# A change to a kernel

A Trainium2 kernel in raw Bass. Each change is traced through the code before it is run; then its result is given, and at the end why.

## The inputs

From the reference program:

~~~python
kernel_name = 'mk_vit_tower_cls_d1_tok_img256_r4_722f26'
~~~

The reference program's inputs, by name, type and shape:

~~~text
x: float32 [4, 64, 128, 64]
cls_tok: float32 [1, 1, 64]
L0_tok_W: float32 [64, 1152]
L0_attn_Wq: float32 [64, 64]
L0_attn_bq: float32 [64]
L0_attn_Wk: float32 [64, 64]
L0_attn_bk: float32 [64]
L0_attn_Wv: float32 [64, 64]
L0_attn_bv: float32 [64]
L0_attn_beta: float32 [2]
L0_ffn_Wg: float32 [64, 8]
L0_ffn_bg: float32 [8]
L0_ffn_W1: float32 [8, 64, 256]
L0_ffn_b1: float32 [8, 256]
L0_ffn_W2: float32 [8, 256, 64]
L0_ffn_b2: float32 [8, 64]
~~~

## The kernel

This version passes the check below. Parts that the changes do not touch are left out, as marked.

~~~python
from contextlib import ExitStack
import numpy as np
import concourse.bass as bass
from concourse import mybir
F32 = mybir.dt.float32
F16 = mybir.dt.float16
ALU = mybir.AluOpType
ACT = mybir.ActivationFunctionType
AX_X = mybir.AxisListType.X
B, C, T, V = 4, 64, 128, 64
PATCH, STRIDE = 16, 8
NP = T // STRIDE
NBLK = NP + 1
NF = 2 * (PATCH // 2 + 1)
D = 64
SEQ = V * NP
TILES = SEQ // 128
ALL = B * TILES + 1
CLS = B * SEQ
COLS = CLS + B
E, H = 8, 256
HT = E * H // 128
EPS = 1e-5
WSCALE = 64.0
# ... lines 25 to 31 left out
def build(nc, x, cls_tok, wf, wqk, wv, beta, wg, bg, w1, b1, w2, b2,
          dft, ident, qtab, ktab, negmask, before, sel, out):
    ctx = ExitStack()
    with ctx:
        def sb(name, shape, dt=F32):
            return ctx.enter_context(nc.sbuf_tensor(name, shape, dt))
        def sem(name):
            return ctx.enter_context(nc.semaphore(name))
# ... lines 40 to 43 left out
        AD, AE = ALL * D, ALL * E * E
        P32 = later(4 * SEQ, 2 * SEQ).rearrange("p (r n) -> p r n", r=2)
        Phi, Plo = (later(2 * SEQ * k, 2 * SEQ).bitcast(F16).rearrange("p (r n) -> p r n", r=4) for k in range(2))
        hid = later(0, 4 * SEQ).rearrange("p (r n) -> p r n", r=4)
        wspread = later(4 * SEQ, 2 * SEQ).rearrange("p (r n) -> p r n", r=2)
        own = 6 * SEQ
        normed2 = later(own, AD).rearrange("p (t d) -> p t d", d=D)
# ... lines 51 to 53 left out
        esum = later(own + 2 * AD + 2 * AE, SEQ)
        eterm = later(own + 2 * AD + 2 * AE + SEQ, SEQ)
        ident32 = sb("ident32", [128, 128])
        ident16 = sb("ident16", [128, 128], F16)
        wf_sb = sb("wf_sb", [OG * NF, OGROUPS, 128])
        dft_sb = sb("dft_sb", [OG * NF, OG * PATCH])
        G = sb("G", [128, 4, 2, 64])
# ... lines 61 to 66 stand in the diff
        squares = sb("squares", [128, TILES, D])
        normed = sb("normed", [128, TILES, 2, D])
        stats = sb("stats", [128, 5, TILES])
        half = sb("half", [128, TILES])
        xT = sb("xT", [D + 1, SEQ])
        QA = sb("QA", [128, COLS], F16)
# ... lines 73 to 78 stand in the diff
        Vh = sb("Vh", [128, B * TILES, D + 1], F16)
        Vl = sb("Vl", [128, B * TILES, D + 1], F16)
        Vc = sb("Vc", [1, D + 1])
        Pc = sb("Pc", [1, SEQ])
        Pz32 = sb("Pz32", [128, B * TILES])
        Pzh = sb("Pzh", [128, B * 33], F16)
        Pzl = sb("Pzl", [128, B * 33], F16)
        Pzc = sb("Pzc", [1, B])
        mpart = sb("mpart", [128, TILES, 3])
        mneg = sb("mneg", [128, TILES], F16)
# ... lines 89 to 95 stand in the diff
        w2_sb = sb("w2_sb", [128, HT, D])
        b1_sb = sb("b1_sb", [128, HT])
        wT = w1f[:, :].bitcast(F16)
        b2f = sb("b2f", [128, D])
        B2A = sb("B2A", [128, D], F16)
        B2B = sb("B2B", [128, D], F16)
        sel_sb = sb("sel_sb", [128, E // 2, 128], F16)
        wgf = sb("wgf", [128, E])
        GA = sb("GA", [128, E], F16)
        GB = sb("GB", [128, E], F16)
        bg_sb = sb("bg_sb", [128, E])
        before_sb = sb("before_sb", [128, E * E])
        logits = sb("logits", [128, ALL, E])
        rank = sb("rank", [128, ALL, E])
        top = sb("top", [128, ALL])
# ... lines 111 to 117 left out
        ps = ctx.enter_context(nc.psum_tensor("ps", [128, 8, 512], F32))
        def banks(first, count=1):
            return ps[:, first:first + count, :].rearrange("p b n -> p (b n)")
# ... lines 121 to 131 left out
        ones_set = sem("ones_set")
# ... lines 133 to 143 left out
        tok_done = sem("tok_done")
# ... lines 145 to 171 left out
        plo_done = sem("plo_done")
        hi_used = sem("hi_used")
# ... lines 174 to 180 stand in the diff
        cq_scored = sem("cq_scored")
        cq_exp = sem("cq_exp")
# ... lines 183 to 200 left out
        wT_hi = sem("wT_hi")
        wT_lo = sem("wT_lo")
# ... lines 203 to 208 stand in the diff
        term_ready = sem("term_ready")
        sum_ready = sem("sum_ready")
# ... lines 211 to 217 left out
        PART_RING, P_RING, SCORE_RING = 4, 2, 2
# ... lines 219 to 221 left out
        PAIRS = E // 2
# ... lines 223 to 233 left out
        N2 = B + 1
        LAST_SIDE = ("class scores", "T0", "T1", "T2", "G0", "class sums")
        FIRST_SIDE = ("W0", "T3", "W1", "G1", "hidden", "W2", "W3", "W4")
        EARLY = {2: "T4"}
        def tile_at(x):
            return 2 * (2 * (x // 4) + x % 2) + x % 4 // 2
# ... lines 240 to 245 left out
        def _(sp):
            for b in range(B):
# ... lines 248 to 253 left out
                if b >= 1:
                    sp.wait_ge(x_landed[b - 1], 64)
                    sp.sem_inc(x_ready, 1)
            sp.wait_ge(x_landed[B - 1], 64)
            sp.sem_inc(x_ready, 1)
            for b in range(B):
                sp.dma_start(KA[64:128, b * SEQ:(b + 1) * SEQ], ktab[:, 0:SEQ]).then_inc(ktab_landed, 16)
            sp.dma_start(KA[64:128, CLS:COLS], ktab[:, SEQ:SEQ + B]).then_inc(ktab_landed, 16)
# ... lines 262 to 264 left out
            sp.dma_start(w2_sb[:, :, :], w2.rearrange("e (j p) d -> p (e j) d", p=128)).then_inc(ffn_w_landed, 16)
# ... lines 266 to 274 left out
            with sp.Fori(0, B) as b:
                sp.wait_ge(tokens_done, b + 1)
                sp.dma_start(out[bass.ds(b, 1), 1:SEQ + 1, :].rearrange("a (i p) d -> p (a i) d", p=128),
                             h_tok[:, bass.ds(b * TILES, TILES), :]).then_inc(stored, 16)
            sp.wait_ge(stored, 16 * (B + 1))
        @block.scalar
        def _(act):
# ... lines 282 to 291 left out
            def square(k, rows, tiles):
                act.wait_ge(ln_centred, k + 1)
                nc.scalar.activation(squares[0:rows, 0:tiles, :], centred[0:rows, 0:tiles, :], ACT.Square).then_inc(ln_squared, 1)
            def copy_parts(b, first):
                act.wait_ge(emb_done, b + 1)
                if not first:
                    act.wait_ge(tok_done, b)
                for a in range(2):
                    rows = slice(64 * a, 64 * a + 64)
                    by_patch = banks(0, 3)[rows, V * a:V * (a + NP)].rearrange("p (n v) -> p v n", v=V)
                    nc.scalar.activation(parts[rows, :].rearrange("p (v n) -> p v n", n=NP), by_patch, ACT.Copy).then_inc(parts_copied, 1)
            def project_hi(k, cols, n):
                act.wait_ge(qk_done, k + 1)
                nc.scalar.activation(QB[0:64, cols], banks(6, 2)[0:64, 0:n], ACT.Copy, scale=QSCALE).then_inc(q_hi, 1)
                nc.scalar.activation(KB[64:128, cols], banks(6, 2)[64:128, 0:n], ACT.Copy).then_inc(k_hi, 1)
            square(0, B, 1)
            copy_parts(0, True)
            project_hi(0, slice(CLS, COLS), B)
# ... lines 310 to 320 stand in the diff
            nc.scalar.activation(B2A[:, :], b2f[:, :], ACT.Copy).then_inc(b2_hi, 1)
            def row_of_maxima(b):
                for k in range(2):
                    act.wait_ge(side_full[k], side(b, 10, k))
                    nc.scalar.activation(QA[64:65, bass.ds(b * SEQ + 512 * k, 512)], ps[64:65, 6 + k, :],
                                         ACT.Copy).then_inc(side_free[k], 1)
            def exponentials(b, last=False):
                for t in range(TILES):
                    act.wait_ge(score_done, b * TILES + t + 1)
                    act.wait_ge(hi_used, b * TILES + t + 1)
                    nc.scalar.activation(Phi[:, t % PART_RING, :], banks(2 * (t % 2), 2), ACT.Exp).then_inc(phi_done, 1)
# ... lines 332 to 338 stand in the diff
                    if t == 1 and not (isinstance(b, int) and b == 0):
                        square(N2 + b - 1, 128, TILES)
                    if last and 1 <= t <= len(LAST_SIDE):
                        beside(LAST_SIDE[t - 1])
            def beside(what):
                if what == "class scores":
                    act.wait_ge(consts_set, 3)
                    act.wait_ge(cq_scored, 1)
                    nc.scalar.activation(Pz32[:, :], ps[:, 6, 0:B * TILES], ACT.Exp).then_inc(cq_exp, 1)
                    nc.scalar.activation(diagonal(Pzh), ps[:, 6, 0:B * TILES].rearrange("p (b t) -> p b t", b=B), ACT.Exp).then_inc(cq_exp, 1)
                    nc.scalar.activation(Pzc[:, :], ps[0:1, 6, B * TILES:B * TILES + B], ACT.Exp).then_inc(cq_exp, 1)
                elif what[0] == "T":
                    c = int(what[1])
                    act.wait_ge(n2_T, c + 1)
                    nc.scalar.activation(FA[0:64, tokens_of(c)], banks(6, 2)[0:64, 0:128 * tile_count(c)], ACT.Copy).then_inc(f_hi, 1)
                elif what == "G1":
                    gate_exponentials(1)
                elif what[0] == "W":
                    c = int(what[1])
                    act.wait_ge(wT_cleared, 1)
                    act.wait_ge(wT_done, c + 1)
                    nc.scalar.activation(wT[0:64, wT_cols(c)], banks(6, 2)[0:64, 0:wT_count(c)], ACT.Copy).then_inc(wT_hi, 1)
                elif what == "hidden":
                    act.wait_ge(hcls_biased, 1)
                    nc.scalar.activation(hcls[:, :, :], hcls[:, :, :], ACT.Gelu).then_inc(hcls_gelu, 1)
# ... lines 364 to 367 left out
            act.sem_inc(exp_done, SCORE_RING)
# ... lines 369 to 371 left out
            with act.Fori(1, B - 1) as b:
                exponentials(b)
                row_of_maxima(b + 1)
# ... lines 375 to 393 stand in the diff
                    if u % 2 == 1:
                        p = u // 2
# ... lines 396 to 412 stand in the diff
        def _(dve):
            nc.vector.memset(h_tok[:, B * TILES, :], 0.0).then_inc(clstok_cleared, 1)
# ... lines 415 to 417 left out
            nc.vector.tensor_tensor(fold[:, :], ident32[:, 0:D], ident32[:, D:2 * D], ALU.add).then_inc(ident16_set, 1)
            nc.vector.memset(xT[D:D + 1, :], 1.0).then_inc(ones_set, 1)
            nc.vector.memset(QA[64:96, :], 0.0).then_inc(ones_set, 1)
            nc.vector.memset(Vh[:, :, D:D + 1], 1.0).then_inc(ones_set, 1)
            nc.vector.memset(Vl[:, :, D:D + 1], 0.0).then_inc(ones_set, 1)
            nc.vector.memset(Vc[:, D:D + 1], 1.0).then_inc(ones_set, 1)
            dve.wait_ge(emb_w_summed, 1)
            for k in range(-(-OGROUPS // OBANK)):
                o = OG * OBANK * k
                m = min(OG * OBANK, 64 - o)
                for h in range(2):
                    rows = slice(64 * h, 64 * h + 64)
# ... lines 430 to 432 left out
            nc.vector.tensor_scalar(qtab_sb[96:128, :], qtab_sb[96:128, :], qcol[96:128, 0:1], None, ALU.mult).then_inc(qaug_scaled, 1)
# ... lines 434 to 436 left out
            nc.vector.scalar_tensor_tensor(QA[96:128, 0:SEQ], qhi[96:128, 0:SEQ], qcol[96:128, 1:2],
                                           qtab_sb[96:128, 0:SEQ], ALU.mult, ALU.add).then_inc(qaug_ready, 1)
            nc.vector.scalar_tensor_tensor(QA[96:128, CLS:COLS], qhi[96:128, SEQ:SEQ + B], qcol[96:128, 1:2],
                                           qtab_sb[96:128, SEQ:SEQ + B], ALU.mult, ALU.add).then_inc(qaug_ready, 1)
            dve.wait_ge(qaug_ready, 1)
            for b in range(1, B):
                nc.vector.tensor_copy(QA[96:128, b * SEQ:(b + 1) * SEQ], QA[96:128, 0:SEQ]).then_inc(qaug_ready, 1)
            def spread(a, shape):
                return a.unsqueeze(2).broadcast_to(shape)
            def norm_centre(k, src, rows, tiles):
                r, s = slice(0, rows), slice(0, tiles)
                nc.vector.tensor_reduce(stats[r, 0, s], src, AX_X, ALU.add).then_inc(ln_sum, 1)
                dve.wait_ge(ln_sum, k + 1)
                nc.vector.tensor_scalar(stats[r, 1, s], stats[r, 0, s], 1.0 / D, None, ALU.mult).then_inc(ln_mean, 1)
                dve.wait_ge(ln_mean, k + 1)
                nc.vector.tensor_tensor(centred[r, s, :], src, spread(stats[r, 1, s], [rows, tiles, D]), ALU.subtract).then_inc(ln_centred, 1)
            def norm_variance(k, rows, tiles):
                r, s = slice(0, rows), slice(0, tiles)
                dve.wait_ge(ln_squared, k + 1)
                nc.vector.tensor_reduce(stats[r, 2, s], squares[r, s, :], AX_X, ALU.add).then_inc(ln_sumsq, 1)
                dve.wait_ge(ln_sumsq, k + 1)
                nc.vector.tensor_scalar(stats[r, 3, s], stats[r, 2, s], 1.0 / D, EPS, ALU.mult, ALU.add).then_inc(ln_var, 1)
            def norm_scale(k, rows, tiles, to=None):
                r, s = slice(0, rows), slice(0, tiles)
                dve.wait_ge(ln_rstd, k + 1)
                nc.vector.tensor_tensor(normed[r, s, 0, :] if to is None else to, centred[r, s, :], spread(stats[r, 4, s], [rows, tiles, D]), ALU.mult).then_inc(ln_done, 1)
            def take_transposed(k, n):
                dve.wait_ge(norm_T, k + 1)
                nc.vector.tensor_copy(xT[0:D, 0:n], banks(4, 2)[0:D, 0:n]).then_inc(xT_copied, 1)
            def project_lo(k, cols, n):
                dve.wait_ge(q_hi, k + 1)
                nc.vector.tensor_copy(QA[0:64, cols], QB[0:64, cols]).then_inc(hi_again, 1)
                nc.vector.scalar_tensor_tensor(QB[64:128, cols], banks(6, 2)[0:64, 0:n], QSCALE, QB[0:64, cols],
                                               ALU.mult, ALU.subtract).then_inc(q_lo, 1)
                dve.wait_ge(k_hi, k + 1)
                nc.vector.tensor_copy(KA[0:64, cols], KB[64:128, cols]).then_inc(hi_again, 1)
                nc.vector.tensor_tensor(KB[0:64, cols], banks(6, 2)[64:128, 0:n], KB[64:128, cols], ALU.subtract).then_inc(k_lo, 1)
            def take_values(k, tiles):
                dve.wait_ge(v_done, k + 1)
                values = ps[:, 4, :].rearrange("p (t d) -> p t d", d=D)
                nc.vector.tensor_copy(Vh[:, tiles, 0:D], values).then_inc(v_hi, 1)
                dve.wait_ge(v_hi, k + 1)
                nc.vector.tensor_tensor(Vl[:, tiles, 0:D], values, Vh[:, tiles, 0:D], ALU.subtract).then_inc(v_copied, 1)
            def take_tokens(b):
                dve.wait_ge(tok_done, b + 1)
# ... lines 482 to 486 left out
            for free in (v_copied, q_lo, k_lo):
                dve.sem_inc(free, 1)
            dve.wait_ge(cls_landed, 16)
            norm_centre(0, h_tok[0:B, B * TILES:ALL, :], B, 1)
            norm_variance(0, B, 1)
            norm_scale(0, B, 1)
            take_transposed(0, B)
            project_lo(0, slice(CLS, COLS), B)
            dve.wait_ge(v_done, 1)
            nc.vector.tensor_copy(Vc[:, 0:D], ps[0:1, 4, 0:D]).then_inc(v_copied, 1)
            dve.sem_inc(v_hi, 1)
            take_tokens(0)
            norm_variance(1, 128, TILES)
# ... lines 500 to 510 stand in the diff
            def class_maxima(b):
                if not (isinstance(b, int) and b == 0):
# ... lines 513 to 519 left out
            def tile_maxima(b, first, last):
                for i in range(first, last):
# ... lines 522 to 524 left out
            def all_maxima(b):
# ... lines 526 to 528 left out
                nc.vector.tensor_reduce(QA[64:65, bass.ds(CLS + b, 1)], mcls[:, 0:3], AX_X, ALU.max, negate=True).then_inc(mcls_ready, 1)
            def second_centre(c):
                apart(dve)
                dve.wait_ge(attn_added, c + 2)
                norm_centre(N2 + c, h_tok[:, bass.ds(c * TILES, TILES), :], 128, TILES)
            def second_scale(c):
# ... lines 535 to 541 stand in the diff
                r = rden[:, :].rearrange("p (a i) -> p a i", a=2).unsqueeze(3).broadcast_to([128, 2, 4, D])
                nc.vector.tensor_tensor(attn[:, :, :].rearrange("p (a i) d -> p a i d", a=2), sums[:, :, :, 0:D], r, ALU.mult).then_inc(acc_free, 1)
            def norm_low(c):
                dve.wait_ge(f_hi, c + 1)
                nc.vector.tensor_tensor(FA[64:128, tokens_of(c)], banks(6, 2)[0:64, 0:128 * tile_count(c)],
                                        FA[0:64, tokens_of(c)], ALU.subtract).then_inc(f_lo, 1)
# ... lines 548 to 565 left out
            def gate_weights(q):
# ... lines 567 to 571 left out
                step(q, 9, nc.vector.tensor_reduce(csum[:, 0, s], chosen[:, s, :], AX_X, ALU.add))
                step(q, 10, nc.vector.reciprocal(csum[:, 1, s], csum[:, 0, s]))
                for g in range(2):
                    nc.vector.tensor_tensor(wcur[:, s, g, 0:E], chosen[:, s, :], csum[:, 1, s].unsqueeze(2).broadcast_to([128, n, E]),
                                            ALU.mult).then_inc(w_ready, 1)
            def weights_low(c):
                dve.wait_ge(wT_hi, c + 1)
                nc.vector.tensor_tensor(wT[32:32 + E, wT_cols(c)], banks(6, 2)[32:32 + E, 0:wT_count(c)],
                                        wT[32:32 + E, wT_cols(c)], ALU.subtract).then_inc(wT_lo, 1)
            dve.sem_inc(acc_free, 1)
# ... lines 582 to 584 left out
            dve.wait_ge(w1_hi, 2)
            nc.vector.scalar_tensor_tensor(WB[:, :], w1f[:, 0:E * H], WSCALE, WA[:, :], ALU.mult, ALU.subtract).then_inc(w1_lo, 1)
# ... lines 587 to 592 stand in the diff
            nc.vector.memset(wT[64:128, :], 0.0).then_inc(wT_cleared, 1)
            class_maxima(1)
# ... lines 595 to 597 left out
            with dve.Fori(1, B - 1) as b:
# ... lines 599 to 601 left out
                norm_variance(N2 + b - 1, 128, TILES)
# ... lines 603 to 611 left out
            nc.vector.tensor_tensor(diagonal(Pzl), Pz32[:, :].rearrange("p (b t) -> p b t", b=B), diagonal(Pzh), ALU.subtract).then_inc(cq_split, 1)
# ... lines 613 to 622 left out
            nc.vector.scalar_tensor_tensor(mine, ps[0:B, 7, 0:D], rcls[:, :], mine, ALU.mult, ALU.add).then_inc(cq_added, 1)
            normalise(B - 1)
            second_centre(B - 1)
            gate_weights(0)
            norm_variance(N2 + B - 1, 128, TILES)
# ... lines 628 to 635 stand in the diff
                dve.wait_ge(fold_done, b + 1)
                nc.vector.tensor_tensor(tokens, ps[:, 6, :].rearrange("p (t d) -> p t d", d=D), tokens, ALU.add).then_inc(tokens_done, 1)
            def beside(what):
                if what[0] == "T":
                    norm_low(int(what[1]))
                elif what == "G1":
                    gate_ranks(1)
                    gate_weights(1)
                elif what[0] == "W":
                    weights_low(int(what[1]))
                elif what == "hidden":
# ... lines 647 to 672 stand in the diff
                                    wcur[0:B, B * TILES, 0, 0:E].unsqueeze(2).broadcast_to([B, E, D]), ALU.mult).then_inc(ocls_step, 1)
            nc.vector.tensor_tensor(mine, ps[0:B, 6, 0:D], mine, ALU.add).then_inc(ocls_step, 1)
            dve.wait_ge(ocls_step, 2)
# ... lines 676 to 683 stand in the diff
            nc.gpsimd.memset(half[:, :], -0.5).then_inc(consts_set, 1)
# ... lines 685 to 691 stand in the diff
                nc.gpsimd.tensor_tensor(stats[r, 4, s], stats[r, 3, s], half[r, s], ALU.pow).then_inc(ln_rstd, 1)
            pool.wait_ge(consts_set, 3)
            rstd(0, B, 1)
            with pool.Fori(1, B + 1) as k:
                rstd(k, 128, TILES)
            pool.sem_inc(attn_added, 1)
            def add_attention(b):
                apart(pool)
                pool.wait_ge(acc_free, b + 2)
                tokens = h_tok[:, bass.ds(b * TILES, TILES), :]
                nc.gpsimd.tensor_tensor(tokens, tokens, attn[:, :, :], ALU.add).then_inc(attn_added, 1)
            def low_parts(b, first, last):
                for t in range(first, last):
                    pool.wait_ge(exp_done, b * TILES + t + 1 + SCORE_RING)
                    pool.wait_ge(lo_used, b * TILES + t + 1)
                    nc.gpsimd.tensor_tensor(Plo[:, t % PART_RING, :], P32[:, t % P_RING, :], Phi[:, t % PART_RING, :],
                                            ALU.subtract).then_inc(plo_done, 1)
            pool.sem_inc(plo_done, P_RING)
            low_parts(0, 0, TILES)
            add_attention(0)
            with pool.Fori(1, B) as b:
                low_parts(b, 0, 3)
                rstd(N2 + b - 1, 128, TILES)
                low_parts(b, 3, TILES)
# ... lines 716 to 721 stand in the diff
            for r in range(OGROUPS):
                at = OG * PATCH * (r % OBANK)
                last = nc.tensor.matmul(ps[:, r // OBANK, at:at + OG * PATCH], wf_sb[:, r, :], dft_sb[:, :], start=True, stop=True)
            last.then_inc(emb_w_summed, 1)
            def embed(b, first):
                pe.wait_ge(x_ready, b + 1)
                if not first:
                    pe.wait_ge(parts_copied, 2 * b)
                blocks = xs[:, bass.ds(b * XB, XB)].rearrange("p (j q v) -> p j q v", q=4, v=V)
                for c, j0 in enumerate(range(0, NBLK, 8)):
# ... lines 732 to 736 left out
            def sum_halves(b, first):
                pe.wait_ge(parts_copied, 2 * (b + 1))
                if not first:
                    pe.wait_ge(tok_copied, b)
# ... lines 741 to 752 stand in the diff
                pe.wait_ge(k_lo, k + 1)
                for c in range(0, n, 512):
                    m = min(512, n - c)
                    last = nc.tensor.matmul(ps[:, 6 + c // 512, 0:m], wqk_sb[:, :], xT[:, c:c + m], start=True, stop=True)
                last.then_inc(qk_done, 1)
                for i in range(tiles):
                    last = nc.tensor.matmul(ps[0:rows, 4, D * i:D * i + D], xT[:, i * 128:i * 128 + rows], wv_sb[:, :], start=True, stop=True)
                last.then_inc(v_done, 1)
            pe.wait_ge(emb_w_ready, 6)
            embed(0, True)
# ... lines 763 to 775 stand in the diff
            def own(b, turn, bank):
                before_it = side(b, turn, bank) - 1
                if not (isinstance(before_it, int) and before_it == 0):
                    pe.wait_ge(side_free[bank], before_it)
            def turn(b, n):
                if n == 0:
                    own(b, n, 0)
                    for i in range(TILES):
                        nc.tensor.matmul(ps[:, 6, i:i + 1], QA[:, cols(b, 128 * i, 128)], KA[:, CLS:CLS + 1], start=True, stop=True)
                    nc.tensor.matmul(ps[0:1, 6, TILES:TILES + 1], QA[:, COLS - 1:COLS], KA[:, CLS:CLS + 1],
                                     start=True, stop=True).then_inc(side_full[0], 1)
                elif n == 1:
# ... lines 788 to 820 left out
            def sum_tile(i):
                return ps[:, 4 + i // 4, (D + 1) * (i % 4):(D + 1) * (i % 4 + 1)]
            def values_high(b, t):
# ... lines 824 to 826 left out
                for i in range(TILES):
                    for g, VX in enumerate((Vh, Vl)):
                        last = nc.tensor.matmul(sum_tile(i), Phi[:, t % PART_RING, 128 * i:128 * i + 128], VX[:, bass.ds(b * TILES + t, 1), :],
                                                start=(t == 0 and i % 4 == 0 and g == 0), stop=False, skip_group_check=True)
                last.then_inc(hi_used, 1)
            def values_low(b, t):
# ... lines 833 to 847 stand in the diff
                scores(b, 0)
                scores(b, 1)
            def attend(b, more):
                turn(b, 11)
                for t in range(TILES):
# ... lines 853 to 858 left out
                    if not more and t < len(LAST_SIDE):
                        beside(LAST_SIDE[t])
                    if t + 2 < TILES:
# ... lines 862 to 871 stand in the diff
                    last = nc.tensor.transpose(banks(6, 2)[0:D, 128 * i:128 * i + 128], normed2[:, c * TILES + i, :], ident32[:, :])
                last.then_inc(n2_T, 1)
            def gate(q):
                pe.wait_ge(w1_lo, 2)
                s = GATE_PARTS[q]
                for i in range(s.start, s.stop):
                    for g, W in enumerate((GA, GB)):
                        last = nc.tensor.matmul(ps[:, 6, E * i:E * i + E], FA[:, 128 * i:128 * i + 128], W[:, :], start=(g == 0), stop=(g == 1))
                last.then_inc(gate_done, 1)
            def transposed_weights(c):
                pe.wait_ge(w_ready, 2 if c < B - 1 else 4)
                for i in range(tile_count(c)):
                    last = nc.tensor.transpose(banks(6, 2)[0:64, 128 * i:128 * i + 128],
# ... lines 885 to 897 left out
            def class_sums():
# ... lines 899 to 904 left out
                nc.tensor.matmul(ps[0:B, 7, 0:D + 1], Pzc[:, :], Vc[:, :], start=False, stop=True).then_inc(cq_acc, 1)
            def class_hidden():
                for n in range(HT):
                    for g, W in enumerate((WA, WB)):
                        last = nc.tensor.matmul(ps[:, 6, B * n:B * n + B], W[:, 128 * n:128 * n + 128], FA[:, CLS:COLS], start=(g == 0), stop=(g == 1))
                last.then_inc(hcls_done, 1)
            def taken(what):
                n = int(what[1]) if what[1].isdigit() else 0
                pe.wait_ge(*{"class scores": (cq_exp, 3), "class sums": (cq_added, 1), "hidden": (hcls_biased, 1), "T": (f_lo, n + 1),
                             "G": (gate_step, GATE_STEPS * n + 1), "W": (wT_lo, n + 1), "S": (spread_copied, n + 1)}[what if len(what) > 2 else what[0]])
            held = [None]
            def beside(what):
                if held[0]:
                    taken(held[0])
                held[0] = what
                {"class scores": class_scores, "class sums": class_sums, "hidden": class_hidden,
                 "T": lambda: transposed_norm(int(what[1])), "G": lambda: gate(int(what[1])), "W": lambda: transposed_weights(int(what[1])),
                 "S": lambda: spread_weights(0, int(what[1]))}[what if len(what) > 2 else what[0]]()
# ... lines 923 to 929 stand in the diff
            pe.wait_ge(v_copied, B + 2)
            pe.wait_ge(qaug_ready, B + 1)
# ... lines 932 to 934 left out
            first_scores(0)
            with pe.Fori(0, B - 1) as b:
# ... lines 937 to 961 stand in the diff
                    pe.sem_inc(step_used, 1)
                else:
                    last.then_inc(step_used, 1)
            def spread_weights(b, p):
                for k in range(2):
                    last = nc.tensor.matmul(ps[:, 6 + k, :], sel_sb[:, p, :], wT[:, cols(b, 512 * k, 512)], start=True, stop=True)
                last.then_inc(spread_done, 1)
            def fold_sum(b):
                pe.wait_ge(sum_ready, (b + 1) * (PAIRS - 1))
                for i in range(TILES):
                    to = ps[:, 6, D * i:D * i + D]
                    nc.tensor.matmul(to, esum[:, 128 * i:128 * i + 128], fold[:, :], start=True, stop=False)
# ... lines 974 to 986 stand in the diff
                        p = u // 2
                        if first:
                            beside(f"S{p}")
                        else:
                            if p == 0:
                                pe.wait_ge(tokens_done, b)
                            else:
                                pe.wait_ge(spread_copied, b * PAIRS + p)
                            spread_weights(b, p)
                    outputs(b, u)
                    if first:
                        beside(FIRST_SIDE[u])
                    elif u == 0:
# ... lines 1000 to 1005 stand in the diff
            experts(0, first=True)
# ... lines 1007 to 1009 left out
            for g, W in enumerate((B2A, B2B)):
                nc.tensor.matmul(ps[0:B, 6, 0:D], wT[:, CLS:COLS], W[:, :], start=(g == 0), stop=(g == 1))
            for e in range(E):
                for j in range(2):
# ... lines 1014 to 1021 stand in the diff
    f, p = np.arange(PATCH // 2 + 1)[:, None], np.arange(PATCH)[None, :]
    angle = 2 * np.pi * f * p / PATCH
# ... lines 1024 to 1026 left out
    pos = np.concatenate([np.arange(1, SEQ + 1), np.zeros(B)])
# ... lines 1028 to 1030 left out
    qtab = np.zeros((32, SEQ + B), np.float32)
# ... lines 1032 to 1034 left out
    ktab = np.zeros((64, SEQ + B), np.float16)
    ktab[0] = 1
    ktab[32:44] = np.concatenate([hi, lo, hi])
    before = (np.arange(E)[None, :] < np.arange(E)[:, None]).astype(np.float32).reshape(1, E * E)
# ... lines 1039 to 1074 left out
~~~

## The check

Each version is built for the chip and then run in the instruction-level simulator with its race detector on. The run must end, and the outputs must be finite and agree with the reference within bounds. A version can fail by a data race, a semaphore race, a deadlock, NaN or inf, wrong values, a read of memory that it has not written, or a refusal by the build. The simulator fills memory that was never written with NaN and refuses most reads of bytes that still belong to an earlier tile.

## Change 1, to the kernel above

~~~diff
--- before.py
+++ after.py
@@ -61,6 +61,7 @@
         parts = sb("parts", [128, SEQ])
         fold = sb("fold", [128, D])
         wqk_sb = sb("wqk_sb", [D + 1, 128])
+        W2A, W2B = (parts[:, SEQ // 2 * k:SEQ // 2 * (k + 1)].bitcast(F16).rearrange("p (n d) -> p n d", d=D) for k in range(2))
         wv_sb = sb("wv_sb", [D + 1, D])
         h_tok = sb("h_tok", [128, B * TILES + 1, D])
         centred = sb("centred", [128, TILES, D])
@@ -73,6 +74,7 @@
         QB = sb("QB", [128, COLS], F16)
         KA = sb("KA", [128, COLS], F16)
         KB = sb("KB", [128, COLS], F16)
+        Hh, Hl = (t[:, 0:4 * SEQ].rearrange("p (r n) -> p r n", r=4) for t in (QA, QB))
         qtab_sb = sb("qtab_sb", [128, SEQ + B])
         qhi = sb("qhi", [128, SEQ + B], F16)
         qcol = sb("qcol", [128, 2])
@@ -89,7 +91,7 @@
         mcls = sb("mcls", [1, 4])
         rden = sb("rden", [128, TILES])
         attn = sb("attn", [128, TILES, D])
-        FA = sb("FA", [128, CLS + 512 * 2], F16)
+        FA = sb("FA", [128, CLS + 128], F16)
         w1f = sb("w1f", [128, COLS // 2])
         WA = sb("WA", [128, E * H], F16)
         WB = sb("WB", [128, E * H], F16)
@@ -174,7 +176,6 @@
         lo_used = sem("lo_used")
         v_hi = sem("v_hi")
         cq_split = sem("cq_split")
-        acc_done = sem("acc_done")
         acc_recip = sem("acc_recip")
         acc_free = sem("acc_free")
         attn_added = sem("attn_added")
@@ -203,6 +204,10 @@
         hid_done = sem("hid_done")
         gelu_done = sem("gelu_done")
         step_used = sem("step_used")
+        h_hi = sem("h_hi")
+        h_lo = [sem("h_lo_even"), sem("h_lo_odd")]
+        w2_hi = sem("w2_hi")
+        w2_lo = sem("w2_lo")
         pair_done = sem("pair_done")
         spread_done = sem("spread_done")
         spread_copied = sem("spread_copied")
@@ -310,11 +315,13 @@
             square(1, 128, TILES)
             with act.Fori(0, B - 1) as b:
                 copy_parts(b + 1, False)
+                square(b + 2, 128, TILES)
                 project_hi(b + 1, bass.ds(b * SEQ, SEQ), SEQ)
-                square(b + 2, 128, TILES)
             project_hi(B, slice((B - 1) * SEQ, B * SEQ), SEQ)
             act.wait_ge(ffn_w_landed, 80)
             nc.scalar.activation(WA[:, :], w1f[:, 0:E * H], ACT.Copy, scale=WSCALE).then_inc(w1_hi, 1)
+            act.wait_ge(tok_done, B)
+            nc.scalar.activation(W2A, w2_sb[:, :, :], ACT.Copy, scale=WSCALE).then_inc(w2_hi, 1)
             act.wait_ge(gate_w_landed, 64)
             nc.scalar.activation(GA[:, :], wgf[:, :], ACT.Copy, scale=WSCALE).then_inc(w1_hi, 1)
             act.wait_ge(b2_landed, 32)
@@ -332,7 +339,7 @@
                     act.wait_ge(plo_done, b * TILES + t + 1)
                     nc.scalar.activation(P32[:, t % P_RING, :], banks(2 * (t % 2), 2), ACT.Exp).then_inc(exp_done, 1)
                     if t == 0:
-                        act.wait_ge(acc_done, b + 1)
+                        act.wait_ge(lo_used, b * TILES + PART_RING)
                         for k in range(2):
                             act.wait_ge(side_full[k], side(b, 11, k))
                             nc.scalar.activation(Pc[:, 512 * k:512 * k + 512], ps[0:1, 6 + k, :], ACT.Exp).then_inc(side_free[k], 1)
@@ -375,19 +382,16 @@
             exponentials(B - 1, last=True)
             gate_exponentials(0)
             def gelu(b, x):
-                n = tile_at(x)
+                n = tile_at(x % HT)
                 act.wait_ge(hid_done, b * HT + x + 1)
-                if not (isinstance(b, int) and x < 4):
-                    act.wait_ge(step_used, b * (HT // 2) + x // 2 - 1)
+                if not (isinstance(b, int) and b == 0 and x < 4):
+                    act.wait_ge(h_lo[x % 2], b * (HT // 2) + x // 2 - 1)
                 nc.scalar.activation(hid[:, x % 4, :], banks(2 * (x % 2), 2), ACT.Gelu,
                                      bias=b1_sb[:, n:n + 1], scale=1.0 / WSCALE).then_inc(gelu_done, 1)
-            def experts(b, first=False):
-                if not first:
-                    gelu(b, 0)
-                    gelu(b, 1)
+            def experts(b, first=False, last=False):
                 for u in range(HT // 2):
                     for x in (2 * u + 2, 2 * u + 3):
-                        if x < HT:
+                        if x < HT or not last:
                             gelu(b, x)
                     if first and u in EARLY:
                         beside(EARLY[u])
@@ -396,17 +400,17 @@
                         act.wait_ge(spread_done, b * PAIRS + p + 1)
                         if not (first and p < 2):
                             act.wait_ge(term_ready, b * PAIRS + p - 1)
-                        nc.scalar.activation(wspread[:, p % 2, :], banks(6, 2), ACT.Copy).then_inc(spread_copied, 1)
+                        nc.scalar.activation(wspread[:, p % 2, :], banks(6, 2), ACT.Copy, scale=1.0 / WSCALE).then_inc(spread_copied, 1)
                     if first:
                         beside(FIRST_SIDE[u])
-                        if u == 0:
-                            square(N2 + B, 128, 1)
             gelu(0, 0)
             gelu(0, 1)
             square(N2 + B - 1, 128, TILES)
+            square(N2 + B, 128, 1)
             experts(0, first=True)
-            with act.Fori(1, B) as b:
+            with act.Fori(1, B - 1) as b:
                 experts(b)
+            experts(B - 1, last=True)
             act.wait_ge(ocls_step, 4)
             act.dma_start(out[:, 0, :], h_tok[0:B, B * TILES, :]).then_inc(stored, 16)
         @block.vector
@@ -500,11 +504,11 @@
             norm_scale(1, 128, TILES)
             with dve.Fori(0, B - 1) as b:
                 take_transposed(b + 1, SEQ)
-                project_lo(b + 1, bass.ds(b * SEQ, SEQ), SEQ)
-                take_values(b + 1, bass.ds(b * TILES, TILES))
                 take_tokens(b + 1)
                 norm_variance(b + 2, 128, TILES)
+                project_lo(b + 1, bass.ds(b * SEQ, SEQ), SEQ)
                 norm_scale(b + 2, 128, TILES)
+                take_values(b + 1, bass.ds(b * TILES, TILES))
             take_transposed(B, SEQ)
             project_lo(B, slice((B - 1) * SEQ, B * SEQ), SEQ)
             take_values(B, slice((B - 1) * TILES, B * TILES))
@@ -535,7 +539,7 @@
                 norm_scale(N2 + c, 128, TILES, normed2[:, bass.ds(c * TILES, TILES), :])
             def normalise(b):
                 sums = ps[:, 4:6, 0:4 * (D + 1)].rearrange("p a (i d) -> p a i d", d=D + 1)
-                dve.wait_ge(acc_done, b + 2)
+                dve.wait_ge(lo_used, (b + 1) * TILES + PART_RING)
                 nc.vector.reciprocal(rden[:, :].rearrange("p (a i) -> p a i", a=2), sums[:, :, :, D]).then_inc(acc_recip, 1)
                 dve.wait_ge(acc_recip, b + 1)
                 dve.wait_ge(attn_added, b + 1)
@@ -587,6 +591,8 @@
             nc.vector.scalar_tensor_tensor(GB[:, :], wgf[:, :], WSCALE, GA[:, :], ALU.mult, ALU.subtract).then_inc(w1_lo, 1)
             dve.wait_ge(b2_hi, 1)
             nc.vector.tensor_tensor(B2B[:, :], b2f[:, :], B2A[:, :], ALU.subtract).then_inc(b2_lo, 1)
+            dve.wait_ge(w2_hi, 1)
+            nc.vector.scalar_tensor_tensor(W2B, w2_sb[:, :, :], WSCALE, W2A, ALU.mult, ALU.subtract).then_inc(w2_lo, 1)
             dve.wait_ge(emb_done, B)
             nc.vector.memset(wcur, 0.0).then_inc(wcur_cleared, 1)
             dve.wait_ge(w1_lo, 1)
@@ -628,8 +634,6 @@
             second_scale(B - 1)
             dve.wait_ge(cq_added, 1)
             norm_centre(N2 + B, h_tok[:, B * TILES:ALL, :], 128, 1)
-            norm_variance(N2 + B, 128, 1)
-            norm_scale(N2 + B, 128, 1, normed2[:, B * TILES:ALL, :])
             def add_tokens(b):
                 tokens = h_tok[:, bass.ds(b * TILES, TILES), :]
                 apart(dve)
@@ -647,26 +651,42 @@
                     dve.wait_ge(hcls_done, 1)
                     nc.vector.scalar_tensor_tensor(hcls[:, :, :], ps[:, 6, 0:HT * B].rearrange("p (n c) -> p n c", c=B), 1.0 / WSCALE,
                                                    b1_sb[:, :].unsqueeze(2).broadcast_to([128, HT, B]), ALU.mult, ALU.add).then_inc(hcls_biased, 1)
-            def experts(b, first=False):
-                for p in range(PAIRS):
+            def split(b, x):
+                dve.wait_ge(gelu_done, b * HT + x + 1)
+                if not (isinstance(b, int) and b == 0 and x < 4):
+                    dve.wait_ge(step_used, b * (HT // 2) + x // 2 - 1)
+                nc.vector.tensor_copy(Hh[:, x % 4, :], hid[:, x % 4, :]).then_inc(h_hi, 1)
+                if x % 2 == 1:
+                    dve.wait_ge(h_hi, b * HT + x + 1)
+                    nc.vector.tensor_tensor(Hl[:, x % 4, :], hid[:, x % 4, :], Hh[:, x % 4, :], ALU.subtract).then_inc(h_lo[1], 1)
+            def term(b, p, first):
+                dve.wait_ge(spread_copied, b * PAIRS + p + 1)
+                dve.wait_ge(pair_done, b * PAIRS + p + 1)
+                if p == 0:
+                    nc.vector.tensor_tensor(esum, banks(4, 2), wspread[:, 0, :], ALU.mult).then_inc(term_ready, 1)
+                else:
+                    if not (first and p == 1):
+                        dve.wait_ge(sum_ready, b * (PAIRS - 1) + p - 1)
+                    nc.vector.tensor_tensor(eterm, banks(4, 2), wspread[:, p % 2, :], ALU.mult).then_inc(term_ready, 1)
+                    dve.wait_ge(term_ready, b * PAIRS + p + 1)
+                    nc.vector.tensor_tensor(esum, esum, eterm, ALU.add).then_inc(sum_ready, 1)
+            def experts(b, first=False, last=False):
+                for u in range(HT // 2):
+                    for x in (2 * u + 2, 2 * u + 3):
+                        if x < HT or not last:
+                            split(b, x)
+                    if first and u in EARLY:
+                        beside(EARLY[u])
+                    if u % 2 == 1:
+                        term(b, u // 2, first)
                     if first:
-                        if 2 * p in EARLY:
-                            beside(EARLY[2 * p])
-                        beside(FIRST_SIDE[2 * p])
-                    elif p == 0:
+                        beside(FIRST_SIDE[u])
+                    elif u == 0:
                         add_tokens(b - 1)
-                    dve.wait_ge(spread_copied, b * PAIRS + p + 1)
-                    dve.wait_ge(pair_done, b * PAIRS + p + 1)
-                    if p == 0:
-                        nc.vector.tensor_tensor(esum, banks(4, 2), wspread[:, 0, :], ALU.mult).then_inc(term_ready, 1)
-                    else:
-                        if not (isinstance(b, int) and p == 1):
-                            dve.wait_ge(sum_ready, b * (PAIRS - 1) + p - 1)
-                        nc.vector.tensor_tensor(eterm, banks(4, 2), wspread[:, p % 2, :], ALU.mult).then_inc(term_ready, 1)
-                        dve.wait_ge(term_ready, b * PAIRS + p + 1)
-                        nc.vector.tensor_tensor(esum, esum, eterm, ALU.add).then_inc(sum_ready, 1)
-                    if first:
-                        beside(FIRST_SIDE[2 * p + 1])
+            split(0, 0)
+            split(0, 1)
+            norm_variance(N2 + B, 128, 1)
+            norm_scale(N2 + B, 128, 1, normed2[:, B * TILES:ALL, :])
             experts(0, first=True)
             dve.wait_ge(ocls_done, 1)
             nc.vector.tensor_tensor(ocls[:, :, :], ps[0:B, 7, :].rearrange("p (e d) -> p e d", d=D),
@@ -676,8 +696,9 @@
             nc.vector.tensor_reduce(scls[:, :], ocls[:, :, :].rearrange("p e d -> p d e"), AX_X, ALU.add).then_inc(ocls_step, 1)
             dve.wait_ge(ocls_step, 3)
             nc.vector.tensor_tensor(mine, mine, scls[:, :], ALU.add).then_inc(ocls_step, 1)
-            with dve.Fori(1, B) as b:
+            with dve.Fori(1, B - 1) as b:
                 experts(b)
+            experts(B - 1, last=True)
             add_tokens(B - 1)
         @block.gpsimd
         def _(pool):
@@ -685,7 +706,6 @@
             nc.gpsimd.memset(Pzh[:, :], 0.0).then_inc(consts_set, 1)
             nc.gpsimd.memset(Pzl[:, :], 0.0).then_inc(consts_set, 1)
             nc.gpsimd.memset(normed[:, :, 1, :], 0.0).then_inc(ones_set, 1)
-            nc.gpsimd.memset(FA[:, CLS + 128:CLS + SEQ], 0.0).then_inc(ones_set, 1)
             def rstd(k, rows, tiles):
                 pool.wait_ge(ln_var, k + 1)
                 r, s = slice(0, rows), slice(0, tiles)
@@ -716,6 +736,12 @@
                 add_attention(b)
             rstd(N2 + B - 1, 128, TILES)
             rstd(N2 + B, 128, 1)
+            def split_low(b, x):
+                pool.wait_ge(h_hi, b * HT + x + 1)
+                nc.gpsimd.tensor_tensor(Hl[:, x % 4, :], hid[:, x % 4, :], Hh[:, x % 4, :], ALU.subtract).then_inc(h_lo[0], 1)
+            with pool.Fori(0, B) as b:
+                for x in range(0, HT, 2):
+                    split_low(b, x)
         @block.tensor
         def _(pe):
             pe.wait_ge(emb_w_landed, 32)
@@ -741,12 +767,13 @@
                 for i in range(TILES):
                     last = nc.tensor.matmul(ps[:, 3, D * i:D * i + D], parts[:, 128 * i:128 * i + 128], fold[:, :], start=True, stop=True)
                 last.then_inc(tok_done, 1)
-            def projections(k, tiles, rows):
+            def transposed(k, tiles, rows):
                 pe.wait_ge(ln_done, k + 1)
                 pe.wait_ge(v_copied, k + 1)
                 for i in range(tiles):
                     last = nc.tensor.transpose(banks(4, 2)[:, 128 * i:128 * i + rows], normed[0:rows, i, :, :].rearrange("p g d -> p (g d)"), ident32[0:rows, 0:rows])
                 last.then_inc(norm_T, 1)
+            def projections(k, tiles, rows):
                 n = rows * tiles
                 pe.wait_ge(xT_copied, k + 1)
                 pe.wait_ge(q_lo, k + 1)
@@ -763,13 +790,16 @@
             pe.wait_ge(ident_landed, 16)
             pe.wait_ge(ident16_set, 2)
             pe.wait_ge(proj_w_landed, 32)
-            pe.wait_ge(ones_set, 7)
+            pe.wait_ge(ones_set, 6)
+            transposed(0, 1, B)
             projections(0, 1, B)
             sum_halves(0, True)
             with pe.Fori(0, B - 1) as b:
                 embed(b + 1, False)
+                transposed(b + 1, TILES, 128)
+                sum_halves(b + 1, False)
                 projections(b + 1, TILES, 128)
-                sum_halves(b + 1, False)
+            transposed(B, TILES, 128)
             projections(B, TILES, 128)
             def cols(b, t, n):
                 return bass.ds(b * SEQ + t, n)
@@ -833,15 +863,14 @@
                 pe.wait_ge(plo_done, b * TILES + t + 1 + P_RING)
                 for i in range(TILES):
                     last = nc.tensor.matmul(sum_tile(i), Plo[:, t % PART_RING, 128 * i:128 * i + 128], Vh[:, bass.ds(b * TILES + t, 1), :],
-                                            start=False, stop=False, skip_group_check=True)
+                                            start=False, stop=(t == TILES - 1), skip_group_check=True)
                 last.then_inc(lo_used, 1)
             def class_values(b):
                 for k in range(2):
                     pe.wait_ge(side_free[k], side(b, 11, k))
                 for i in range(TILES):
-                    last = nc.tensor.matmul(sum_tile(i), Pc[:, 128 * i:128 * i + 128], Vc[:, :],
-                                            start=False, stop=True, skip_group_check=True)
-                last.then_inc(acc_done, 1)
+                    nc.tensor.matmul(sum_tile(i), Pc[:, 128 * i:128 * i + 128], Vc[:, :],
+                                     start=False, stop=False, skip_group_check=True)
             def first_scores(b):
                 for k in range(2):
                     pe.wait_ge(side_free[k], side(b, 10, k))
@@ -862,10 +891,10 @@
                         scores(b, t + 2)
                     if t > 0:
                         values_low(b, t - 1)
+                class_values(b)
                 if more:
                     first_scores(b + 1)
                 values_low(b, TILES - 1)
-                class_values(b)
             def transposed_norm(c):
                 pe.wait_ge(ln_done, N2 + c + 1)
                 for i in range(tile_count(c)):
@@ -923,7 +952,6 @@
             TURNS = [[0, 1], [2, 3], [4], [5, 6], [7], [8], [9], [10]]
             pe.sem_inc(hi_used, PART_RING)
             pe.sem_inc(lo_used, PART_RING)
-            pe.sem_inc(acc_done, 1)
             pe.wait_ge(q_lo, B + 2)
             pe.wait_ge(k_lo, B + 2)
             pe.wait_ge(hi_again, 2 * (B + 1))
@@ -937,25 +965,27 @@
                 attend(b, True)
             attend(B - 1, False)
             def hidden(b, x):
-                n = tile_at(x)
+                n = tile_at(x % HT)
                 if not (isinstance(b, int) and b == 0 and x < 2):
                     pe.wait_ge(gelu_done, b * HT + x - 1)
                 for g, W in enumerate((WA, WB)):
                     for k in range(2):
-                        last = nc.tensor.matmul(ps[:, 2 * (x % 2) + k, :], W[:, 128 * n:128 * n + 128], FA[:, cols(b, 512 * k, 512)],
+                        last = nc.tensor.matmul(ps[:, 2 * (x % 2) + k, :], W[:, 128 * n:128 * n + 128], FA[:, cols(b + x // HT, 512 * k, 512)],
                                                 start=(g == 0), stop=(g == 1))
                 last.then_inc(hid_done, 1)
             def outputs(b, u):
-                pe.wait_ge(gelu_done, b * HT + 2 * u + 2)
-                if isinstance(b, int) and u == 0:
+                for o in range(2):
+                    pe.wait_ge(h_lo[o], b * (HT // 2) + u + 1)
+                if isinstance(b, int) and b == u == 0:
                     pe.wait_ge(acc_free, B + 1)
                 elif u % 2 == 0:
                     pe.wait_ge(term_ready, b * PAIRS + u // 2)
                 for k in range(2):
-                    for o in range(2):
-                        x = 2 * u + o
-                        last = nc.tensor.matmul(ps[64 * o:64 * o + 64, 4 + k, :], w2_sb[:, tile_at(x), :], hid[:, x % 4, 512 * k:512 * k + 512],
-                                                start=(u % 2 == 0), stop=(u % 2 == 1))
+                    for g, (W, HX) in enumerate(((W2A, Hh), (W2B, Hh), (W2A, Hl))):
+                        for o in range(2):
+                            x = 2 * u + o
+                            last = nc.tensor.matmul(ps[64 * o:64 * o + 64, 4 + k, :], W[:, tile_at(x), :], HX[:, x % 4, 512 * k:512 * k + 512],
+                                                    start=(u % 2 == 0 and g == 0), stop=(u % 2 == 1 and g == 2))
                 if u % 2 == 1:
                     last.then_inc(pair_done, 1)
                     pe.wait_ge(pair_done, b * PAIRS + u // 2 + 1)
@@ -974,13 +1004,11 @@
                     nc.tensor.matmul(to, wT[:, cols(b, 128 * i, 128)], B2A[:, :], start=False, stop=False)
                     last = nc.tensor.matmul(to, wT[:, cols(b, 128 * i, 128)], B2B[:, :], start=False, stop=True)
                 last.then_inc(fold_done, 1)
-            def experts(b, first=False):
+            def experts(b, first=False, last=False):
                 for u in range(HT // 2):
                     for x in (2 * u + 2, 2 * u + 3):
-                        if x < HT:
+                        if x < HT or not last:
                             hidden(b, x)
-                        else:
-                            hidden(b + 1, x - HT)
                     if first and u in EARLY:
                         beside(EARLY[u])
                     if u % 2 == 1:
@@ -1000,6 +1028,7 @@
                         pe.wait_ge(spread_copied, b * PAIRS)
                         fold_sum(b - 1)
             pe.wait_ge(ffn_w_landed, 80)
+            pe.wait_ge(w2_lo, 1)
             pe.wait_ge(exp_done, B * TILES + SCORE_RING)
             hidden(0, 0)
             hidden(0, 1)
@@ -1014,8 +1043,9 @@
                     last = nc.tensor.matmul(ps[0:B, 7, D * e:D * e + D], hcls[:, 2 * e + j, :], w2_sb[:, 2 * e + j, :], start=(j == 0), stop=(j == 1))
             last.then_inc(ocls_done, 1)
             pe.wait_ge(ocls_step, 2)
-            with pe.Fori(1, B) as b:
+            with pe.Fori(1, B - 1) as b:
                 experts(b)
+            experts(B - 1, last=True)
             pe.wait_ge(spread_copied, B * PAIRS)
             fold_sum(B - 1)
 def _tables():
~~~

### Trace

1. The hunks, in order.
 - `W2A, W2B`: fp16 views of the two halves of `parts` (512 fp32 = 1024 fp16 = 16×64 each).
 - `Hh, Hl`: views of columns 0:4096 of `QA`, `QB`.
 - `FA` shrinks from CLS+1024 to CLS+128 columns.
 - Semaphores: `acc_done` goes; `h_hi`, two `h_lo`, `w2_hi`, `w2_lo` come.
 - ACT: `square(b+2)` before `project_hi(b+1)`; W2A is written; the Pc guard uses `lo_used`; gelu waits on `h_lo`; `wspread` is scaled by 1/64; `square(N2+B)` comes earlier; the last pass is peeled.
 - DVE: embedding loop reordered; `normalise` waits on `lo_used`; W2B written; `split` and `term` added; class norm moved after two splits; last pass peeled.
 - Pool: the FA memset goes, `split_low` comes.
 - PE: `transposed` parted from `projections`, `ones_set` 7→6, `class_values` moved ahead of `values_low(b, 7)`, stop flags, three-term `outputs`, `hidden` index, last pass peeled, `w2_lo` wait.

2. W2 views. Does anything still read `parts` when ACT writes W2A? The readers are the `sum_halves` matmuls. ACT holds at `act.wait_ge(tok_done, B)`, which is 4, one per call, so all four are complete. The ACT writers of `parts` feed those matmuls through `parts_copied`. DVE writes W2B after `w2_hi`, and `w2_sb` has landed by `ffn_w_landed` 80, waited on ACT before. PE waits `w2_lo` 1 before `hidden(0, 0)`. Shapes [128,16,64] agree. Closed.

3. `FA` size and `ones_set`. The gate reads 128·i for i<33, ending at 4224 = CLS+128. Class hidden reads CLS:COLS. The old last trip read a fifth block; now x≥16 is skipped when `last`, so the largest `b + x // HT` is 2+1=3, columns up to 4096. T4 fills the class block, and `h_tok` class rows are cleared. `ones_set` printed increments: xT, QA, Vh, Vl, Vc, and `normed` on Pool: 6. It matches.

4. Embedding order, trip b=0. PE: `embed(1)`, `transposed(1)` needs `ln_done` 2 (`norm_scale(1)` before the loop) and `v_copied` 2 (one `sem_inc`, one class copy). Then `sum_halves(1)` needs `parts_copied` 4 from `copy_parts(1)`, which needs `emb_done` 2 and `tok_done` 1. DVE: `take_transposed(1)`, then `take_tokens(1)` at `tok_done` 2. ACT then passes `square(2)`, given the centring in the token step (its body is left out), and `project_hi(1)` at `qk_done` 2. DVE `norm_variance(2)` needs that square, which comes before `project_hi(1)` on ACT. No circle.
 Trip b=1: `transposed(2)` needs `ln_done` 3 and `v_copied` 3; both come from DVE trip 0, whose last needs are `q_hi` 2, `k_hi` 2 and `v_done` 2, all from PE's preceding trip. The last trip b=2 gives `norm_scale(4)`, and `transposed(4)` after the loop needs `ln_done` 5.

5. Embedding buffers. Can `norm_scale(b+2)` overwrite `normed` while PE transposes it? DVE passed `norm_T` b+2 in `take_transposed(b+1)` first. Can `xT` be overwritten under `projections(k-1)`? `norm_T` of k comes from a PE instruction after them, and the Trainium skill (TensorE) says matmuls complete in program order. `centred` is rewritten after `norm_variance(b+1)` saw `ln_squared` and after `norm_T` covered `norm_scale(b+1)`. `transposed` overwrites bank 4 only after `v_copied`; `sum_halves` is in bank 3 while DVE reads 4 and 5. No overlap in the same bank and quadrant appears.

6. `lo_used` in place of `acc_done`. It starts at 4 and gains 8 per block. `normalise(b)` waits (b+1)·8+4: 12 for b=0, 36 for b=3, met exactly by `values_low(b, 7)`. `class_values(b)` is earlier on PE, so the in-order completion covers its sums too. The Pc guard waits 8b+4: 4 at b=0, 12 at b=1, so `class_values(0)` has read Pc.
 Can ACT block PE here? Before `values_low(b-1, 7)` PE runs `first_scores(b)`, needing exponentials of block b-1 and the earlier maxima row; ACT has done those when it reaches t=0 of block b. Pool's last low part needs the old block's `exp_done`. No circle. Flags: `class_values` has start=False after the t=0 start, and every tile ends with stop at t=7. Closed.

7. `Hh`/`Hl` over `QA`/`QB`. Who still reads the queries? `split(0, 0)` waits `gelu_done` 1, gelu waits `hid_done` 1, and `hidden(0, 0)` follows all of `attend(B - 1, False)` on PE, class scores included. Pool's first write to QB waits `h_hi` 1, on the same chain. ACT's `row_of_maxima` writes precede gelu on ACT, with PE reads between. Columns CLS and up are outside the views.

8. Ring counts. x=4: gelu waits `h_lo[0]`≥1, so Pool finished x=0, and DVE's `Hh` copy was before that. x=5 waits `h_lo[1]`≥1. Split x=4 waits `step_used`≥1 (`outputs(0, 0)` done, slots 0 and 1). x=16: `h_lo[0]`≥7 is x=12, `step_used`≥7 is `outputs(0, 6)`; slot 0 both. b=1, x=2: `h_lo[0]`≥8 is x=14, `step_used`≥8 is `outputs(0, 7)`; slot 2. b=3 is an int, but the exemption asks b==0, so the waits stay. Pool's `Hl` write inherits the `step_used` wait through `h_hi`. The odd DVE subtraction waits `h_hi` for its own copy, as the Trainium skill (VectorE) requires of a same-engine read. Totals: 2+16+16+16+14=64 splits, 32 by Pool.

9. `outputs(b, u)` needs `h_lo`≥8b+u+1, exactly x=2u and 2u+1. Per bank, start falls on u even, g=0, once for each o, at partitions 0:64 and 64:128. The Trainium skill (PSUM) gives the zero region as bank × quadrants, so the o=1 start spares o=0. All operands are fp16. The sum is 64 times the result and `wspread` carries 1/64; bias and class paths use unscaled `B2A`/`B2B`/`w2_sb`. The dropped W2B·Hl product is second order.

10. Side work in the first pass. PE order is W0, S0, T3, T4, W1, S1, G1, hidden, S2, W2, W3, S3, W4; ACT and DVE follow it. Can DVE's split before side work lock? Split x=2u+2 needs `outputs(u-1)`, which needs splits 2u-2 and 2u-1, older. PE's S0 needs `wT_lo` 1, done in DVE u=0 after splits 2 and 3; those need hidden 2 and 3, issued earlier on PE. `term(0, 0)` needs `pair_done` 1 from `outputs(0, 1)`, whose splits are done. G1 on DVE comes after split 9, which PE has already fed. No circle.

11. Early class square: ACT waits `ln_centred` for N2+B after `square(N2 + B - 1)`. DVE reaches that centring after `norm_variance(N2+B-1)`, `second_scale` and `cq_added`, all fed by earlier ACT work. Pool does `rstd(N2 + B)` before any `split_low`, so `norm_scale` is fed. T4 waits `ln_done` after it.

12. Terms. For b≥1, `esum` is rewritten at u=1, after `add_tokens(b-1)` at u=0 waited `fold_done`. p=1 waits `sum_ready` 3b. `outputs(b, 0)` waits `term_ready` 4b, so banks 4 and 5 are free. After experts(3), the last fold finds `sum_ready` 12.

13. No fault was found. The riskiest access is Pool's `Hl` write over `QB` and its ring slots; `pool.wait_ge(h_hi, b * HT + x + 1)` closes it, behind DVE's `gelu_done` and `step_used` waits. The left-out token and side-count lines keep some doubt. The forecast is a pass.

Verdict before the run: it passes the check (chance of passing: 88 in 100).

### Result

The version passed the check.

## Why change 1 passed

A near version failed with a data race:

~~~text
PsumBankConflict: PSUM bank conflict (core 0): PE WRITE(ps) and the earlier DVE READ(ps) both use PSUM bank 4, partitions 0-31, and nothing orders them: the earlier instruction is DVE instruction #361 and engine PE is only synchronized with DVE instructions through #360.
Prior Instruction I-1469 : DVE TensorTensor wait:S[sum_ready]>=R[DVE_tmp_1466] out=[dt.float32@xs_set+15616:[[17408, 128], [1, 1024]]] in=[dt.float32@ps_set+2048:[[4096, 128], [1, 1024]], dt.float32@xs_set+5120:[[17408, 128], [1, 1024]]] op=AluOpType.mult  update:S[term_ready]++1
[cut]
~~~

From that version to this one:

~~~diff
--- before.py
+++ after.py
@@ -977,5 +977,5 @@
                 for o in range(2):
                     pe.wait_ge(h_lo[o], b * (HT // 2) + u + 1)
-                if isinstance(b, int) and u == 0:
+                if isinstance(b, int) and b == u == 0:
                     pe.wait_ge(acc_free, B + 1)
                 elif u % 2 == 0:
~~~

The easiest place to break is the peeled last pass. `experts(B - 1, last=True)` gives `outputs` the Python integer 3, where the old `pe.Fori(1, B)` gave a loop value. In the near version, `isinstance(b, int) and u == 0` is then true for b=3. PE waits `acc_free` 5, met since the attention phase, and skips `term_ready` 12.

Of the remaining waits, `h_lo[1]` 25 comes from `split(2, 17)`, which DVE issues just before `term(2, 3)`. So `outputs(3, 0)` can overwrite banks 4 and 5 while that term reads them. The message agrees: a DVE multiply from bank 4 and `wspread` slot 1, under a register `sum_ready` wait, with PE synchronized only through the DVE instruction before it. The pair is likely `term(2, 3)` and `outputs(3, 0)`, as the message does not print the PE instruction.

`b == u == 0` confines the `acc_free` branch to the first output. At b=3 the `elif` waits `term_ready` 3·4+0 = 12, which is the completion of the multiply in `term(2, 3)`, its only read of banks 4 and 5. The deciding wait comes from the code. The Trainium skill (PSUM) likewise calls for guarding by bank and quadrant.

On a chip. No chip run of this version is shown, and a pass in the simulator leaves that open.

The trace in hindsight. The forecast was right. Step 12 decided it: "`outputs(b, 0)` waits `term_ready` 4b" is true, giving 12 at b=3, but it never tested the `isinstance` branch for the peeled integer pass. Step 8 made that test only for the gelu and split exemptions, and step 13 named another access as riskiest.

Step 4 is false in "all from PE's preceding trip": `q_hi` and `k_hi` are incremented by ACT in `project_hi(1)`, after PE's `qk_done` 2. The absence of a circle stands.

Step 4 leaned on the left-out token body. Steps 3 and 6 leaned on unprinted `tile_count` and `side` lines. The pass settles these doubts for the simulator only.

To carry over. When the last trip of a device loop is peeled into a call with a Python integer, re-evaluate every `isinstance(b, int)` exemption at that integer, and check that the wait for the previous trip's readers of the same PSUM banks is still taken.
